# A change to a kernel

A Trainium2 kernel in Tile for eight cores. Each change is traced through the code before it is run; then its result is given, and at the end why.

## The inputs

From the reference program:

~~~python
kernel_name = 'mk_adaln_d1_jaxref_r4_17a8f1'
_drawn_inputs = setup_float32
def setup_float32(seed: int=0):
    np.random.seed(seed)
    _w = jnp.asarray
    def _L0_attn_setup():
        import jax, jax.numpy as jnp
        import numpy as np
        B, S, D_MODEL, D_K = (4, 512, 256, 1)
        D_QKV = D_MODEL * D_K
        MASK_NEG = -9000000000000000.0
        def _scaled_dot_product_attention(q, k, v):
            d_k = k.shape[-1]
            scores = jnp.einsum('bqd,bkd->bqk', q, k) / jnp.sqrt(jnp.float32(d_k))
            scores = jnp.triu(scores, k=0)
            scores = jnp.where(scores == 0, MASK_NEG, scores)
            attn = jax.nn.softmax(scores, axis=-1)
            return jnp.einsum('bqk,bkd->bqd', attn, v)
        key = jax.random.key(0)
        kx, kw = jax.random.split(key)
        x = jax.random.normal(kx, (B, S, D_MODEL), dtype=jnp.float32)
        W = jax.random.normal(kw, (D_MODEL, 3 * D_QKV), dtype=jnp.float32) * (1.0 / np.sqrt(D_MODEL))
        return {'x': x, 'W': W}
    _L0_attn_in = _L0_attn_setup()
    def _L0_ffn_setup():
        import jax, jax.numpy as jnp
        import numpy as np
        TOP_K = 2
        key = jax.random.key(0)
        k1, k2, k3, k4, k5 = jax.random.split(key, 5)
        B, S, D, F, E = (2, 256, 256, 512, 8)
        return {'x': jax.random.normal(k1, (B, S, D), dtype=jnp.float32), 'router_kernel_DE': jax.random.normal(k2, (D, E), dtype=jnp.float32) * 0.02, 'kernel_gating_EDF': jax.random.normal(k3, (E, D, F), dtype=jnp.float32) * 0.02, 'kernel_up_EDF': jax.random.normal(k4, (E, D, F), dtype=jnp.float32) * 0.02, 'kernel_down_EFD': jax.random.normal(k5, (E, F, D), dtype=jnp.float32) * 0.02}
    _L0_ffn_in = _L0_ffn_setup()
    _L0_c = _w((lambda *s: np.random.randn(*s).astype(np.float32) * 0.05)(4, 256))
    _L0_wmod = _w((lambda *s: np.random.randn(*s).astype(np.float32) * 0.05)(256, 6 * 256) * 256 ** (-0.5))
    _d = {'L0_attn_x': _L0_attn_in['x'], 'L0_attn_W': _L0_attn_in['W'], 'L0_ffn_router_kernel_DE': _L0_ffn_in['router_kernel_DE'], 'L0_ffn_kernel_gating_EDF': _L0_ffn_in['kernel_gating_EDF'], 'L0_ffn_kernel_up_EDF': _L0_ffn_in['kernel_up_EDF'], 'L0_ffn_kernel_down_EFD': _L0_ffn_in['kernel_down_EFD'], 'L0_c': _L0_c, 'L0_wmod': _L0_wmod}
    _x0 = _d['L0_attn_x']
    _d['L0_attn_x'] = jax.random.normal(jax.random.fold_in(jax.random.key(0), 1), (4, 1024, 256), dtype=_x0.dtype)
    del _x0
    return _d
def setup_float32(seed=0):
    import zlib
    import numpy as np
    out = dict(_drawn_inputs(seed))
    spreads = {}
    factors = {'L0_ffn_router_kernel_DE': 8.0,
     'L0_ffn_kernel_gating_EDF': 8.0,
     'L0_ffn_kernel_up_EDF': 8.0,
     'L0_ffn_kernel_down_EFD': 8.0}
    for name, (base, spread) in spreads.items():
        noise = np.random.default_rng([zlib.crc32(name.encode()), seed]).standard_normal(out[name].shape)
        drawn = base * np.exp(spread * noise) if base else spread * noise
        out[name] = jnp.asarray(drawn.astype(out[name].dtype))
    for name, factor in factors.items():
        out[name] = (out[name] * factor).astype(out[name].dtype)
    return out
def setup_inputs():
    return {k: jnp.asarray(v).astype(jnp.bfloat16) for k, v in setup_float32(0).items()}
~~~

## The kernel

This version passes the check below.

~~~python
import concourse.bass as bass
import concourse.tile as tile
from concourse import mybir
from concourse.masks import make_identity
BF = mybir.dt.bfloat16
F32 = mybir.dt.float32
U32 = mybir.dt.uint32
ALU = mybir.AluOpType
ACT = mybir.ActivationFunctionType
AX = mybir.AxisListType
NEG = -9.0e15
CAP = 96
def input_shard_spec():
    return {
        "L0_attn_x": (("core_a", "core_b"), None, None),
        "L0_c": (("core_a", "core_b"), None),
    }
def kernel(tc, ins, outs):
    nc = tc.nc
    x = ins["L0_attn_x"]
    W = ins["L0_attn_W"]
    R = ins["L0_ffn_router_kernel_DE"]
    Kg = ins["L0_ffn_kernel_gating_EDF"]
    Ku = ins["L0_ffn_kernel_up_EDF"]
    Kd = ins["L0_ffn_kernel_down_EFD"]
    cin = ins["L0_c"]
    Wm = ins["L0_wmod"]
    out = outs[0]
    pid = nc.partition_id()
    half = pid % 2
    ET = mybir.EngineType
    with (
        tc.sbuf_pool(name="const", bufs=1) as cp,
        tc.sbuf_pool(name="work", bufs=2) as wp,
        tc.psum_pool(name="ps", bufs=3) as pp,
        tc.psum_pool(name="ps2", bufs=2) as pp2,
        tc.psum_pool(name="ps3", bufs=1) as pp3,
    ):
        xk = cp.tile([128, 4, 2, 256], BF, name="xk")
        xv = x[0].rearrange("(t p two) d -> p t two d", p=128, two=2)
        cT = cp.tile([128, 2], BF, name="cT")
        Wmt = cp.tile([128, 2, 1536], BF, name="Wmt")
        Wmv = Wm.rearrange("(t p) f -> p t f", p=128)
        Wt = cp.tile([128, 2, 768], BF, name="Wt")
        Wv_ = W.rearrange("(t p) f -> p t f", p=128)
        nc.sync.dma_start(out=xk[:, 2:4], in_=xv[:, 2:4])
        with nc.allow_non_contiguous_dma(reason="small column load"):
            nc.scalar.dma_start(out=cT[:], in_=cin[0].rearrange("(t p) -> p t", p=128))
        nc.sync.dma_start(out=Wt[:, :, 0:512], in_=Wv_[:, :, 0:512])
        nc.sync.dma_start(out=Wmt[:, :, 0:512], in_=Wmv[:, :, 0:512])
        nc.sync.dma_start(out=xk[:, 0:2], in_=xv[:, 0:2])
        nc.sync.dma_start(out=Wmt[:, :, 512:768], in_=Wmv[:, :, 512:768])
        nc.sync.dma_start(out=Wt[:, :, 512:768], in_=Wv_[:, :, 512:768])
        nc.sync.dma_start(out=Wmt[:, :, 768:1536], in_=Wmv[:, :, 768:1536])
        Rt = cp.tile([128, 2, 8], BF, name="Rt")
        nc.sync.dma_start(out=Rt[:], in_=R.rearrange("(t p) e -> p t e", p=128))
        Kgt = cp.tile([128, 8, 2, 512], BF, name="Kgt")
        Kut = cp.tile([128, 8, 2, 512], BF, name="Kut")
        Kdt = cp.tile([128, 8, 4, 256], BF, name="Kdt")
        for e in range(8):
            nc.sync.dma_start(out=Kgt[:, e], in_=Kg[e].rearrange("(t p) f -> p t f", p=128))
            nc.sync.dma_start(out=Kut[:, e], in_=Ku[e].rearrange("(t p) f -> p t f", p=128))
            nc.sync.dma_start(out=Kdt[:, e], in_=Kd[e].rearrange("(t p) f -> p t f", p=128))
        nc.scalar.preload_act_table_set("natural_log_exp_and_others")
        eps = cp.tile([128, 1], F32, name="eps")
        nc.vector.memset(eps[:], 1e-5)
        ident = cp.tile([128, 128], BF, name="ident")
        make_identity(nc, ident[:])
        tri = cp.tile([128, 130], BF, name="tri")
        nc.gpsimd.memset(tri[:], 0.0)
        nc.gpsimd.affine_select(
            out=tri[:], in_=tri[:], pattern=[[1, 130]], compare_op=ALU.is_ge,
            fill=NEG, base=-1, channel_multiplier=-1,
        )
        identf = cp.tile([128, 128], F32, name="identf")
        make_identity(nc, identf[:])
        cumL = cp.tile([128, 128], BF, name="cumL")
        nc.gpsimd.memset(cumL[:], 1.0)
        nc.gpsimd.affine_select(
            out=cumL[:], in_=cumL[:], pattern=[[1, 128]], compare_op=ALU.is_gt,
            fill=0.0, base=0, channel_multiplier=-1,
        )
        onesb = cp.tile([128, 128], BF, name="onesb")
        nc.gpsimd.memset(onesb[:], 1.0)
        io8 = cp.tile([128, 8], F32, name="io8")
        nc.gpsimd.iota(io8[:], pattern=[[1, 8]], base=0, channel_multiplier=0, allow_small_or_imprecise_dtypes=True)
        ioS = cp.tile([128, CAP, 8], BF, name="ioS")
        nc.gpsimd.iota(ioS[:], pattern=[[1, CAP], [0, 8]], base=1, channel_multiplier=0, allow_small_or_imprecise_dtypes=True)
        nhalf = cp.tile([128, 8], F32, name="nhalf")
        nc.gpsimd.memset(nhalf[:], -0.5)
        ecst = cp.tile([128, 16], F32, name="ecst")
        nc.gpsimd.memset(ecst[:], 2.718281828459045)
        sc = cp.tile([128, 2], F32, name="sc")
        scb = cp.tile([128, 2], BF, name="scb")
        scB = cp.tile([128, 2, 128], BF, name="scB")
        modc = cp.tile([128, 8], F32, name="modc")
        SA, CA, SB, CB = 0, 2, 4, 6
        def mod_cols(pair, gs):
            ps = pp.tile([128, 512], F32, name="modc_ps", tag="mm")
            for m, g in enumerate(gs):
                for dt in range(2):
                    for kt in range(2):
                        nc.tensor.matmul(
                            ps[:, m * 2 + dt : m * 2 + dt + 1],
                            lhsT=Wmt[:, kt, g * 256 + dt * 128 : g * 256 + dt * 128 + 128],
                            rhs=scb[:, kt : kt + 1], start=(kt == 0), stop=(kt == 1),
                        )
            o = pair * 4
            nc.vector.tensor_copy(out=modc[:, o : o + 2], in_=ps[:, 0:2])
            nc.vector.tensor_scalar_add(modc[:, o + 2 : o + 4], ps[:, 2:4], 1.0)
        st1 = cp.tile([128, 4, 6], F32, name="st1")
        rs1 = cp.tile([128, 4, 2], F32, name="rs1")
        n1 = cp.tile([128, 4, 2, 256], BF, name="n1")
        nT = cp.tile([128, 2, 4, 256], BF, name="nT")
        def bn1(t):
            nc.vector.bn_stats(out=st1[:, t], in_=xk[:, t].rearrange("p j d -> p d j"))
        def rstd1(t0):
            sv6 = st1[:, t0 : t0 + 2].rearrange("p t (j k) -> p t j k", k=3)
            nc.scalar.activation(out=rs1[:, t0 : t0 + 2], in_=sv6[:, :, :, 2], func=ACT.Ln, bias=eps[:], scale=1.0 / 256)
            nc.scalar.activation(out=rs1[:, t0 : t0 + 2], in_=rs1[:, t0 : t0 + 2], func=ACT.Exp, scale=-0.5)
        def norm1(t):
            for j in range(2):
                nc.vector.tensor_scalar(out=n1[:, t, j], in0=xk[:, t, j], scalar1=st1[:, t, 3 * j + 1 : 3 * j + 2],
                                        scalar2=rs1[:, t, j : j + 1], op0=ALU.subtract, op1=ALU.mult)
        def nT_pe(g):
            tps = []
            for dt in range(2):
                tp = pp.tile([128, 512], BF, name="tp", tag="mm")
                for jj in range(4):
                    nc.tensor.transpose(tp[:, jj * 128 : jj * 128 + 128],
                                        n1[:, 2 * g + jj // 2, jj % 2, dt * 128 : dt * 128 + 128], ident[:])
                tps.append(tp)
            return tps
        def nT_ev(g, tps):
            for dt in range(2):
                dst = nT[:, dt, 2 * g : 2 * g + 2].rearrange("p a b -> p (a b)")
                if dt == 0:
                    nc.scalar.copy(out=dst, in_=tps[dt][:])
                else:
                    nc.vector.tensor_copy(out=dst, in_=tps[dt][:])
        wT = cp.tile([128, 2, 2, 256], BF, name="wT")
        cas = cp.tile([128, 2], F32, name="cas")
        sab = cp.tile([128, 2], BF, name="sab")
        M1 = cp.tile([128, 2, 256], BF, name="M1")
        q0 = cp.tile([128, 2], BF, name="q0")
        g0c = cp.tile([128, 2], F32, name="g0c")
        GT = cp.tile([128, 2, 4, 128], BF, name="GT")
        mask = cp.tile([128, 256], BF, name="mask")
        def G_pe(g):
            gps = pp.tile([128, 512], F32, name="gps", tag="mm")
            for d2 in range(2):
                for d1 in range(2):
                    nc.tensor.matmul(gps[:, d2 * 256 : d2 * 256 + 256], lhsT=M1[:, d1, d2 * 128 : d2 * 128 + 128],
                                     rhs=nT[:, d1, 2 * g : 2 * g + 2, bass.ds(half * 128, 128)],
                                     start=(d1 == 0), stop=(d1 == 1))
            return gps
        def G_ev(g, gps):
            for d2 in range(2):
                dst = GT[:, d2, 2 * g : 2 * g + 2].rearrange("p a b -> p (a b)")
                src = gps[:, d2 * 256 : d2 * 256 + 256]
                if d2 == 0:
                    nc.scalar.activation(out=dst, in_=src, func=ACT.Identity, scale=modc[:, CA + d2 : CA + d2 + 1],
                                         bias=g0c[:, d2 : d2 + 1])
                else:
                    nc.vector.tensor_scalar(out=dst, in0=src, scalar1=modc[:, CA + d2 : CA + d2 + 1],
                                            scalar2=g0c[:, d2 : d2 + 1], op0=ALU.mult, op1=ALU.add)
        gab = cp.tile([128, 512], F32, name="gab")
        gw = cp.tile([128, 256], F32, name="gw")
        def gate_pe(g):
            gp = pp.tile([128, 512], F32, name="gp", tag="mm")
            for kt in range(2):
                nc.tensor.matmul(gp[:, 0:256], lhsT=scB[:, kt], rhs=Wmt[:, kt, g * 256 : g * 256 + 256],
                                 start=(kt == 0), stop=(kt == 1))
            return gp
        def gate_ev(k, gp):
            dst = gab[:, k * 256 : k * 256 + 256]
            nc.vector.tensor_scalar(out=gw[:], in0=gp[:, 0:256], scalar1=0.0, scalar2=-1.0e30, op0=ALU.is_lt, op1=ALU.mult)
            nc.vector.scalar_tensor_tensor(out=gw[:], in0=gp[:, 0:256], scalar=0.25, in1=gw[:], op0=ALU.max, op1=ALU.add)
            nc.vector.scalar_tensor_tensor(out=dst, in0=gp[:, 0:256], scalar=-0.25, in1=gw[:], op0=ALU.min, op1=ALU.max)
        Wv = cp.tile([128, 2, 256], BF, name="Wv")
        sv = cp.tile([128, 256], F32, name="sv")
        xr = cp.tile([128, 4, 256], F32, name="xr")
        saB = cp.tile([128, 2, 128], BF, name="saB")
        Rf = cp.tile([128, 2, 8], F32, name="Rf")
        Rc = cp.tile([128, 2, 8], F32, name="Rc")
        bR = cp.tile([128, 8], F32, name="bR")
        sbB = cp.tile([128, 2, 128], F32, name="sbB")
        o256 = cp.tile([128, 128], F32, name="o256")
        nc.gpsimd.memset(o256[:], 1.0 / 256.0)
        def sv_pe():
            sv_ps = pp.tile([128, 512], F32, name="sv_ps", tag="mm")
            for dt in range(2):
                nc.tensor.matmul(sv_ps[:, 0:256], lhsT=saB[:, dt], rhs=Wt[:, dt, 512:768], start=(dt == 0), stop=(dt == 1))
            return sv_ps
        def sv_ev(sv_ps):
            nc.vector.tensor_tensor(out=sv[:], in0=sv_ps[:, 0:256], in1=gab[:, 0:256], op=ALU.mult)
            for t in (2, 3, 0, 1):
                nc.gpsimd.tensor_tensor(out=xr[:, t], in0=xk[:, t, bass.ds(half, 1), :].squeeze(1), in1=sv[:], op=ALU.add)
        def Wv_ev():
            for dt in range(2):
                nc.vector.scalar_tensor_tensor(out=Wv[:, dt], in0=Wt[:, dt, 512:768], scalar=modc[:, CA + dt : CA + dt + 1],
                                               in1=gab[:, 0:256], op0=ALU.mult, op1=ALU.mult)
        def router_pool():
            nc.gpsimd.tensor_copy(out=Rf[:], in_=Rt[:])
            nc.gpsimd.tensor_tensor(out=Rc[:], in0=Rf[:], in1=modc[:, CB : CB + 2].unsqueeze(2).to_broadcast([128, 2, 8]),
                                    op=ALU.mult)
            nc.gpsimd.tensor_copy(out=sbB[:], in_=modc[:, SB : SB + 2].unsqueeze(2).to_broadcast([128, 2, 128]))
        def router_pe():
            r_ps = pp.tile([128, 512], F32, name="r_ps", tag="mm")
            for dt in range(2):
                nc.tensor.matmul(r_ps[:, 0:8], lhsT=o256[:], rhs=Rc[:, dt], start=(dt == 0), stop=(dt == 1))
            for dt in range(2):
                nc.tensor.matmul(r_ps[:, 8:16], lhsT=sbB[:, dt], rhs=Rf[:, dt], start=(dt == 0), stop=(dt == 1))
            nc.vector.tensor_tensor(out=Rc[:], in0=Rc[:], in1=r_ps[:, 0:8].unsqueeze(1).to_broadcast([128, 2, 8]),
                                    op=ALU.subtract)
            nc.vector.tensor_copy(out=bR[:], in_=r_ps[:, 8:16])
        PT = cp.tile([128, 8, 512], BF, name="PT")
        rsum = cp.tile([128, 4], F32, name="rsum")
        x2 = cp.tile([128, 4, 256], F32, name="x2")
        UT = cp.tile([128, 2, 512], BF, name="UT")
        nTf = nT[:].rearrange("p a t k -> p a (t k)")
        def S_pe(t):
            nk = 1024 - 256 * t
            S = pp2.tile([128, 1024], F32, name="S", tag="S")
            for c0 in range(0, nk, 512):
                cw = min(512, nk - c0)
                for kt in range(2):
                    nc.tensor.matmul(S[:, c0 : c0 + cw], lhsT=GT[:, kt, t],
                                     rhs=nTf[:, kt, 256 * t + c0 : 256 * t + c0 + cw],
                                     start=(kt == 0), stop=(kt == 1 and c0 > 0))
                if c0 == 0:
                    nc.tensor.matmul(S[:, 0:256], lhsT=ident[:], rhs=mask[:], start=False, stop=True)
            return S
        def S_max(t, S):
            nk = 1024 - 256 * t
            nm = wp.tile([128, 1], F32, name="nm", bufs=4)
            nc.vector.tensor_reduce(out=nm[:], in_=S[:, 0:nk], axis=AX.X, op=ALU.max, negate=True)
            return nm
        def S_exp(t, S, nm):
            nk = 1024 - 256 * t
            P = wp.tile([128, 1024], BF, name="P")
            sm = wp.tile([128, 1], F32, name="sm", bufs=4)
            nc.scalar.activation(out=P[:, 0:nk], in_=S[:, 0:nk], func=ACT.Exp, bias=nm[:], scale=1.0, accum_out=sm[:])
            return P, sm
        def PT_pe(t, P, j0):
            nk = 1024 - 256 * t
            jn = min(4, nk // 128 - j0)
            tp = pp.tile([128, 512], BF, name="tpP", tag="mm")
            for jj in range(jn):
                nc.tensor.transpose(tp[:, jj * 128 : jj * 128 + 128], P[:, (j0 + jj) * 128 : (j0 + jj) * 128 + 128], ident[:])
            return tp, jn
        def PT_ev(t, j0, r, eng):
            tp, jn = r
            o = PT[:, 2 * t + j0 : 2 * t + j0 + jn, t * 128 : t * 128 + 128]
            i = tp[:, 0 : jn * 128].rearrange("p (a b) -> p a b", b=128)
            if eng == "v":
                nc.vector.tensor_copy(out=o, in_=i)
            else:
                nc.scalar.copy(out=o, in_=i)
        def rsum_ev(t, sm):
            nc.vector.reciprocal(rsum[:, t : t + 1], sm[:])
        def U_pe(g):
            ups = pp.tile([128, 512], F32, name="ups", tag="mm")
            js = [j for j in range(7, 4 * g + 1, -1)] + [4 * g + 1, 4 * g]
            for dt in range(2):
                for i, j in enumerate(js):
                    w = 256 if j >= 4 * g + 2 else 128
                    nc.tensor.matmul(ups[:, dt * 256 : dt * 256 + w], lhsT=n1[:, j // 2, j % 2, dt * 128 : dt * 128 + 128],
                                     rhs=PT[:, j, 256 * g : 256 * g + w], start=(i == 0), stop=(i == len(js) - 1))
            return ups
        def U_ev(g, ups):
            nc.scalar.copy(out=UT[:, 0, 256 * g : 256 * g + 256], in_=ups[:, 0:256])
            nc.vector.tensor_copy(out=UT[:, 1, 256 * g : 256 * g + 256], in_=ups[:, 256:512])
        def O_pe(g):
            ops = pp.tile([128, 512], F32, name="ops", tag="mm")
            for i in range(2):
                t = 2 * g + i
                for dt in range(2):
                    nc.tensor.matmul(ops[:, i * 256 : i * 256 + 256], lhsT=UT[:, dt, t * 128 : t * 128 + 128],
                                     rhs=Wv[:, dt], start=(dt == 0), stop=(dt == 1))
            return ops
        def O_ev(g, ops):
            for i in range(2):
                t = 2 * g + i
                nc.vector.scalar_tensor_tensor(out=x2[:, t], in0=ops[:, i * 256 : i * 256 + 256],
                                               scalar=rsum[:, t : t + 1], in1=xr[:, t], op0=ALU.mult, op1=ALU.add)
        st = {}
        def route(g, on_act):
            x2g = x2[:, 2 * g : 2 * g + 2]
            xT = cp.tile([128, 2, 256], F32, name=f"xT_{g}")
            tps = []
            for dt in range(2):
                tp = pp.tile([128, 512], F32, name="tp2", tag="mm")
                for i in range(2):
                    nc.tensor.transpose(tp[:, i * 128 : i * 128 + 128], x2[:, 2 * g + i, dt * 128 : dt * 128 + 128], identf[:])
                tps.append(tp)
            s6 = cp.tile([128, 6], F32, name=f"s6_{g}")
            nc.vector.bn_stats(out=s6[:], in_=x2g.rearrange("p j d -> p d j"))
            rs = cp.tile([128, 2], F32, name=f"rs_{g}")
            var = s6[:].rearrange("p (j k) -> p j k", k=3)[:, :, 2]
            if not on_act:
                nc.vector.tensor_scalar(out=rs[:], in0=var, scalar1=1.0 / 256, scalar2=1e-5, op0=ALU.mult, op1=ALU.add)
                nc.gpsimd.tensor_tensor(out=rs[:], in0=rs[:], in1=nhalf[:, 0:2], op=ALU.pow)
            nc.scalar.copy(out=xT[:, 0], in_=tps[0][:, 0:256])
            nc.vector.tensor_copy(out=xT[:, 1], in_=tps[1][:, 0:256])
            if on_act:
                nc.scalar.activation(out=rs[:], in_=var, func=ACT.Ln, bias=eps[:], scale=1.0 / 256)
                nc.scalar.activation(out=rs[:], in_=rs[:], func=ACT.Exp, scale=-0.5)
            yield 0
            lg_ps = pp.tile([128, 512], F32, name="lg_ps", tag="mm")
            for i in range(2):
                for dt in range(2):
                    nc.tensor.matmul(lg_ps[:, i * 8 : i * 8 + 8], lhsT=xT[:, dt, i * 128 : i * 128 + 128], rhs=Rc[:, dt],
                                     start=(dt == 0), stop=(dt == 1))
            lg = cp.tile([128, 2, 8], F32, name=f"lg_{g}")
            mx = cp.tile([128, 2, 8], F32, name=f"mx_{g}")
            ix = cp.tile([128, 2, 8], U32, name=f"ix_{g}")
            for i in range(2):
                nc.vector.scalar_tensor_tensor(out=lg[:, i], in0=lg_ps[:, i * 8 : i * 8 + 8], scalar=rs[:, i : i + 1],
                                               in1=bR[:], op0=ALU.mult, op1=ALU.add)
            for i in range(2):
                nc.vector.max(out=mx[:, i], in_=lg[:, i])
            for i in range(2):
                nc.vector.max_index(out=ix[:, i], in_max=mx[:, i], in_values=lg[:, i])
            oh = cp.tile([128, 2, 2, 8], BF, name=f"oh_{g}")
            nc.vector.tensor_tensor(out=oh[:], in0=io8[:].unsqueeze(1).unsqueeze(1).to_broadcast([128, 2, 2, 8]),
                                    in1=ix[:, :, 0:2].unsqueeze(3).to_broadcast([128, 2, 2, 8]), op=ALU.is_equal)
            mk = cp.tile([128, 2, 8], BF, name=f"mk_{g}")
            nc.vector.tensor_tensor(out=mk[:], in0=oh[:, :, 0], in1=oh[:, :, 1], op=ALU.add)
            dl = cp.tile([128, 2, 8], F32, name=f"dl_{g}")
            nc.vector.tensor_tensor(out=dl[:], in0=mx[:], in1=mx[:, :, 0:1].to_broadcast([128, 2, 8]), op=ALU.subtract)
            pe = cp.tile([128, 2, 8], F32, name=f"pe_{g}")
            if on_act:
                nc.scalar.activation(out=pe[:], in_=dl[:], func=ACT.Exp)
            else:
                nc.gpsimd.tensor_tensor(out=pe[:].rearrange("p a b -> p (a b)"), in0=ecst[:],
                                        in1=dl[:].rearrange("p a b -> p (a b)"), op=ALU.pow)
            n2b = cp.tile([128, 2, 256], BF, name=f"n2b_{g}")
            for i in range(2):
                nc.vector.tensor_scalar(out=n2b[:, i], in0=x2[:, 2 * g + i], scalar1=s6[:, 3 * i + 1 : 3 * i + 2],
                                        scalar2=rs[:, i : i + 1], op0=ALU.subtract, op1=ALU.mult)
            yield 1
            pos = pp.tile([128, 512], F32, name="pos", tag="mm")
            nc.tensor.matmul(pos[:, 0:8], lhsT=cumL[:], rhs=mk[:, 0], start=True, stop=True)
            nc.tensor.matmul(pos[:, 8:16], lhsT=onesb[:], rhs=mk[:, 0], start=True, stop=False)
            nc.tensor.matmul(pos[:, 8:16], lhsT=cumL[:], rhs=mk[:, 1], start=False, stop=True)
            selv = cp.tile([128, 2, 8], BF, name=f"selv_{g}")
            nc.vector.scalar_tensor_tensor(out=selv[:].rearrange("p a b -> p (a b)"), in0=pos[:, 0:16], scalar=1.0,
                                           in1=mk[:].rearrange("p a b -> p (a b)"), op0=ALU.add, op1=ALU.mult)
            sel = cp.tile([128, 2, CAP, 8], BF, name=f"sel_{g}")
            for i in range(2):
                nc.vector.tensor_tensor(out=sel[:, i], in0=ioS[:],
                                        in1=selv[:, i].unsqueeze(1).to_broadcast([128, CAP, 8]), op=ALU.is_equal)
            yield 2
            XT = cp.tile([128, 2, 8, CAP], BF, name=f"XT_{g}")
            for eh in range(2):
                for dt in range(2):
                    xp = pp.tile([128, 512], F32, name="xp", tag="mm")
                    for i in range(2):
                        nc.tensor.matmul(xp[:, 0 : 4 * CAP], lhsT=n2b[:, i, dt * 128 : dt * 128 + 128],
                                         rhs=sel[:, i, :, 4 * eh : 4 * eh + 4].rearrange("p s e -> p e s"),
                                         start=(i == 0), stop=(i == 1))
                    dst = XT[:, dt, 4 * eh : 4 * eh + 4].rearrange("p a b -> p (a b)")
                    if dt == 0:
                        nc.scalar.activation(out=dst, in_=xp[:, 0 : 4 * CAP], func=ACT.Identity,
                                             scale=modc[:, CB + dt : CB + dt + 1], bias=modc[:, SB + dt : SB + dt + 1])
                    else:
                        nc.vector.tensor_scalar(out=dst, in0=xp[:, 0 : 4 * CAP], scalar1=modc[:, CB + dt : CB + dt + 1],
                                                scalar2=modc[:, SB + dt : SB + dt + 1], op0=ALU.mult, op1=ALU.add)
            dp = cp.tile([128, 2], F32, name=f"dp_{g}")
            ps = cp.tile([128, 2], F32, name=f"ps_{g}")
            nc.vector.tensor_reduce(out=ps[:], in_=pe[:], axis=AX.X, op=ALU.add)
            nc.vector.reciprocal(ps[:], ps[:])
            nc.vector.tensor_tensor(out=dp[:], in0=pe[:, :, 1], in1=pe[:, :, 0], op=ALU.subtract)
            nc.vector.tensor_tensor(out=dp[:], in0=dp[:], in1=ps[:], op=ALU.mult)
            if on_act:
                nc.scalar.activation(out=dp[:], in_=dp[:], func=ACT.Exp)
            else:
                nc.gpsimd.tensor_tensor(out=dp[:], in0=ecst[:, 0:2], in1=dp[:], op=ALU.pow)
            yield 3
            w12 = cp.tile([128, 2, 2], F32, name=f"w12_{g}")
            nc.vector.tensor_scalar_add(ps[:], dp[:], 1.0)
            nc.vector.reciprocal(w12[:, :, 0], ps[:])
            nc.vector.tensor_tensor(out=w12[:, :, 1], in0=w12[:, :, 0], in1=dp[:], op=ALU.mult)
            wt = cp.tile([128, 2, 8], BF, name=f"wt_{g}")
            wv = cp.tile([128, 2, 2, 8], F32, name=f"wv_{g}")
            nc.vector.tensor_tensor(out=wv[:], in0=oh[:], in1=w12[:].unsqueeze(3).to_broadcast([128, 2, 2, 8]), op=ALU.mult)
            nc.vector.tensor_tensor(out=wt[:], in0=wv[:, :, 0], in1=wv[:, :, 1], op=ALU.add)
            sT = cp.tile([CAP, 8, 2, 128], BF, name=f"sT_{g}")
            for eq in range(2):
                tp = pp.tile([CAP, 4, 2, 128], BF, name="tpS", tag="mm")
                for e in range(4):
                    for i in range(2):
                        nc.tensor.transpose(tp[:, e, i], sel[:, i, :, 4 * eq + e], ident[:])
                nc.vector.tensor_copy(out=sT[:, 4 * eq : 4 * eq + 4], in_=tp[:])
            ws_ps = pp.tile([128, 512], F32, name="ws_ps", tag="mm")
            for e in range(8):
                for i in range(2):
                    nc.tensor.matmul(ws_ps[0:CAP, e : e + 1], lhsT=sel[:, i, :, e], rhs=wt[:, i, e : e + 1],
                                     start=(i == 0), stop=(i == 1))
            ws = cp.tile([CAP, 8], F32, name=f"ws_{g}")
            nc.vector.tensor_copy(out=ws[:], in_=ws_ps[0:CAP, 0:8])
            st[g] = (XT, sT, ws)
            yield 4
        ob = cp.tile([128, 2, 2, 256], BF, name="ob")
        accs = {}
        def up_proj(g, e):
            XT = st[g][0]
            gu = pp2.tile([128, 2, 512], F32, name="gu", tag="S")
            for m, K in ((0, Kgt), (1, Kut)):
                for f in range(4):
                    for dt in range(2):
                        nc.tensor.matmul(gu[:, m, f * CAP : f * CAP + CAP], lhsT=K[:, e, dt, f * 128 : f * 128 + 128],
                                         rhs=XT[:, dt, e], start=(dt == 0), stop=(dt == 1))
            sg = wp.tile([128, 4 * CAP], BF, name="sg", bufs=3)
            nc.scalar.activation(out=sg[:], in_=gu[:, 0, 0 : 4 * CAP], func=ACT.Silu)
            fu = wp.tile([128, 4, CAP], BF, name="fu", bufs=3)
            nc.vector.tensor_tensor(out=fu[:].rearrange("p a b -> p (a b)"), in0=sg[:], in1=gu[:, 1, 0 : 4 * CAP], op=ALU.mult)
            return fu
        def down_proj(g, e, fu):
            ws = st[g][2]
            yp = pp.tile([128, 512], F32, name="yp", tag="mm")
            for f in range(4):
                nc.tensor.matmul(yp[0:CAP, 0:256], lhsT=fu[:, f], rhs=Kdt[:, e, f], start=(f == 0), stop=(f == 3))
            ys = wp.tile([CAP, 256], BF, name="ys", bufs=3)
            nc.vector.scalar_tensor_tensor(out=ys[:], in0=yp[0:CAP, 0:256], scalar=ws[:, e : e + 1],
                                           in1=gab[0:CAP, 256:512], op0=ALU.mult, op1=ALU.mult)
            return ys
        def scatter(g, e, ys):
            sT = st[g][1]
            if e == 0:
                accs[g] = pp3.tile([128, 512], F32, name="acc", tag="acc")
            acc = accs[g]
            for i in range(2):
                nc.tensor.matmul(acc[:, i * 256 : i * 256 + 256], lhsT=sT[:, e, i], rhs=ys[:],
                                 start=(e == 0 and i == 0), stop=(e == 7 and i == 1), skip_group_check=True)
        every = [cp.tile([128, 8, 512], BF, name=f"every{g}") for g in range(2)]
        def finish_group(g):
            nc.vector.tensor_tensor(out=ob[:, g].rearrange("p a b -> p (a b)"), in0=accs[g][:],
                                    in1=x2[:, 2 * g : 2 * g + 2].rearrange("p a b -> p (a b)"), op=ALU.add)
        def send(g):
            with tc.collective(replica_groups=[list(range(8))], shared_outs=[every[g][:]], sems=1) as cc:
                (recv,) = cc.sems
                inc = cc.remote_dma_broadcast_einops(
                    every[g][:], ob[:, g].rearrange("p a b -> p (a b)"), remote_sem=recv, repeat="R p f -> S p R f")
                cc.wait_inc(recv, inc, acquire=[every[g][:]])
            for b in range(4):
                ov = out[b].rearrange("(t r two) d -> r two t d", r=128, two=2)
                for hh in range(2):
                    eng = nc.sync if hh == 0 or g == 1 else nc.scalar
                    eng.dma_start(out=ov[:, hh, 2 * g : 2 * g + 2],
                                  in_=every[g][:, 2 * b + hh].rearrange("p (t d) -> p t d", t=2))
        with tc.manual_schedule(engines={ET.PE, ET.DVE, ET.Activation}):
            wpss = []
            for w in range(2):
                wps = pp.tile([128, 512], BF, name="wps", tag="mm")
                for ft in range(2):
                    for dt in range(2):
                        nc.tensor.transpose(
                            wps[:, ft * 256 + dt * 128 : ft * 256 + dt * 128 + 128],
                            Wt[:, dt, w * 256 + ft * 128 : w * 256 + ft * 128 + 128], ident[:],
                        )
                wpss.append(wps)
            nc.scalar.activation(out=sc[:], in_=cT[:], func=ACT.Exp, scale=-1.0)
            bn1(3)
            nc.vector.tensor_scalar_add(sc[:], sc[:], 1.0)
            bn1(2)
            nc.vector.reciprocal(sc[:], sc[:])
            nc.vector.tensor_tensor(out=scb[:], in0=sc[:], in1=cT[:], op=ALU.mult)
            nc.vector.tensor_copy(out=scB[:], in_=scb[:].unsqueeze(2).to_broadcast([128, 2, 128]))
            rstd1(2)
            norm1(3)
            for w in range(2):
                nc.scalar.copy(out=wT[:, w].rearrange("p a b -> p (a b)"), in_=wpss[w][:])
            norm1(2)
            mod_cols(0, (0, 1))
            nc.vector.tensor_scalar_mul(cas[:], modc[:, CA : CA + 2], 1.0 / 16.0)
            nc.vector.tensor_copy(out=sab[:], in_=modc[:, SA : SA + 2])
            M_ps = pp.tile([128, 512], F32, name="M_ps", tag="mm")
            for dt in range(2):
                for ft in range(2):
                    nc.tensor.matmul(
                        M_ps[:, dt * 256 : dt * 256 + 256],
                        lhsT=wT[:, 0, ft, dt * 128 : dt * 128 + 128], rhs=wT[:, 1, ft, :],
                        start=(ft == 0), stop=(ft == 1),
                    )
            tps = nT_pe(1)
            q_ps = pp2.tile([128, 1024], F32, name="q_ps", tag="S")
            for ft in range(2):
                for dt in range(2):
                    nc.tensor.matmul(q_ps[:, ft : ft + 1], lhsT=Wt[:, dt, ft * 128 : ft * 128 + 128], rhs=sab[:, dt : dt + 1],
                                     start=(dt == 0), stop=(dt == 1))
            for dt in range(2):
                nc.scalar.activation(out=M1[:, dt], in_=M_ps[:, dt * 256 : dt * 256 + 256], func=ACT.Copy,
                                     scale=cas[:, dt : dt + 1])
            nc.vector.tensor_copy(out=saB[:], in_=sab[:].unsqueeze(2).to_broadcast([128, 2, 128]))
            nc.vector.tensor_copy(out=mask[:, 0:128], in_=tri[:, bass.ds(1 - half, 128)])
            nc.vector.tensor_copy(out=mask[:, 128:256], in_=tri[:, 1:129])
            nT_ev(1, tps)
            nc.vector.tensor_scalar_mul(q0[:], q_ps[:, 0:2], 1.0 / 16.0)
            for d2 in range(2):
                for ft in range(2):
                    nc.tensor.matmul(q_ps[:, 512 + d2 : 512 + d2 + 1], lhsT=wT[:, 1, ft, d2 * 128 : d2 * 128 + 128],
                                     rhs=q0[:, ft : ft + 1], start=(ft == 0), stop=(ft == 1))
            gps1 = G_pe(1)
            bn1(1)
            nc.vector.tensor_tensor(out=g0c[:], in0=q_ps[:, 512:514], in1=modc[:, CA : CA + 2], op=ALU.mult)
            bn1(0)
            gp = gate_pe(2)
            G_ev(1, gps1)
            rstd1(0)
            S3 = S_pe(3)
            S2 = S_pe(2)
            svp = sv_pe()
            gate_ev(0, gp)
            nm3 = S_max(3, S3)
            P3, sm3 = S_exp(3, S3, nm3)
            nm2 = S_max(2, S2)
            P2, sm2 = S_exp(2, S2, nm2)
            norm1(1)
            pt3 = PT_pe(3, P3, 0)
            PT_ev(3, 0, pt3, "v")
            norm1(0)
            pt2 = PT_pe(2, P2, 0)
            rsum_ev(3, sm3)
            sv_ev(svp)
            PT_ev(2, 0, pt2, "v")
            rsum_ev(2, sm2)
            tps = nT_pe(0)
            Wv_ev()
            ups1 = U_pe(1)
            U_ev(1, ups1)
            nT_ev(0, tps)
            ops1 = O_pe(1)
            gps0 = G_pe(0)
            O_ev(1, ops1)
            G_ev(0, gps0)
            r1 = route(1, True)
            mod_cols(1, (3, 4))
            router_pool()
            next(r1)
            S1 = S_pe(1)
            router_pe()
            next(r1)
            S0 = S_pe(0)
            nm1 = S_max(1, S1)
            P1, sm1 = S_exp(1, S1, nm1)
            next(r1)
            nm0 = S_max(0, S0)
            P0, sm0 = S_exp(0, S0, nm0)
            pa = PT_pe(1, P1, 0)
            pb = PT_pe(1, P1, 4)
            PT_ev(1, 0, pa, "v")
            PT_ev(1, 4, pb, "v")
            rsum_ev(1, sm1)
            next(r1)
            pa = PT_pe(0, P0, 0)
            PT_ev(0, 0, pa, "v")
            pb = PT_pe(0, P0, 4)
            PT_ev(0, 4, pb, "v")
            rsum_ev(0, sm0)
            next(r1)
            tasks = [(g, e) for g in (1, 0) for e in range(8)]
            fus, yss = {}, {}
            r0 = route(0, False)
            hold = {}
            def side(s):
                if s == 0:
                    hold["u"] = U_pe(0)
                    U_ev(0, hold["u"])
                    gate_ev(1, gate_pe(5))
                elif s == 1:
                    O_ev(0, O_pe(0))
                elif s in (2, 3, 4, 5, 6):
                    next(r0)
            for s in range(18):
                if s < 16:
                    fus[s] = up_proj(*tasks[s], )
                if 1 <= s < 17:
                    yss[s - 1] = down_proj(*tasks[s - 1], fus.pop(s - 1))
                if s >= 2:
                    scatter(*tasks[s - 2], yss.pop(s - 2))
                if s == 9:
                    finish_group(1)
                side(s)
            finish_group(0)
        send(1)
        send(0)
~~~

## The check

Each version is built for the chip and then run in the instruction-level simulator with its race detector on. The run must end, and the outputs must be finite and agree with the reference within bounds. A version can fail by a data race, a semaphore race, a deadlock, NaN or inf, wrong values, a read of memory that it has not written, or a refusal by the build. The simulator fills memory that was never written with NaN and refuses most reads of bytes that still belong to an earlier tile. Tile gives a tile its slot at its first write; tiles of one tag take their slots in the order in which the code first writes them, while other ready work may be reordered; a deadlock over slots is found when the kernel is built.

## Change 1, to the kernel above

~~~diff
--- before.py
+++ after.py
@@ -62,6 +62,8 @@
             nc.sync.dma_start(out=Kut[:, e], in_=Ku[e].rearrange("(t p) f -> p t f", p=128))
             nc.sync.dma_start(out=Kdt[:, e], in_=Kd[e].rearrange("(t p) f -> p t f", p=128))
         nc.scalar.preload_act_table_set("natural_log_exp_and_others")
+        wz = cp.tile([128, 512], BF, name="wz")
+        nc.vector.memset(wz[:], 0.0)
         eps = cp.tile([128, 1], F32, name="eps")
         nc.vector.memset(eps[:], 1e-5)
         ident = cp.tile([128, 128], BF, name="ident")
@@ -84,8 +86,8 @@
         nc.gpsimd.memset(onesb[:], 1.0)
         io8 = cp.tile([128, 8], F32, name="io8")
         nc.gpsimd.iota(io8[:], pattern=[[1, 8]], base=0, channel_multiplier=0, allow_small_or_imprecise_dtypes=True)
-        ioS = cp.tile([128, CAP, 8], BF, name="ioS")
-        nc.gpsimd.iota(ioS[:], pattern=[[1, CAP], [0, 8]], base=1, channel_multiplier=0, allow_small_or_imprecise_dtypes=True)
+        ioS = cp.tile([128, CAP], BF, name="ioS")
+        nc.gpsimd.iota(ioS[:], pattern=[[1, CAP]], base=1, channel_multiplier=0, allow_small_or_imprecise_dtypes=True)
         nhalf = cp.tile([128, 8], F32, name="nhalf")
         nc.gpsimd.memset(nhalf[:], -0.5)
         ecst = cp.tile([128, 16], F32, name="ecst")
@@ -96,7 +98,7 @@
         modc = cp.tile([128, 8], F32, name="modc")
         SA, CA, SB, CB = 0, 2, 4, 6
         def mod_cols(pair, gs):
-            ps = pp.tile([128, 512], F32, name="modc_ps", tag="mm")
+            ps = pp3.tile([128, 512], F32, name="modc_ps", tag="acc")
             for m, g in enumerate(gs):
                 for dt in range(2):
                     for kt in range(2):
@@ -147,17 +149,19 @@
         GT = cp.tile([128, 2, 4, 128], BF, name="GT")
         mask = cp.tile([128, 256], BF, name="mask")
         def G_pe(g):
-            gps = pp.tile([128, 512], F32, name="gps", tag="mm")
+            gps = []
             for d2 in range(2):
+                gp = pp.tile([128, 512], F32, name="gps", tag="mm")
                 for d1 in range(2):
-                    nc.tensor.matmul(gps[:, d2 * 256 : d2 * 256 + 256], lhsT=M1[:, d1, d2 * 128 : d2 * 128 + 128],
+                    nc.tensor.matmul(gp[:, 0:256], lhsT=M1[:, d1, d2 * 128 : d2 * 128 + 128],
                                      rhs=nT[:, d1, 2 * g : 2 * g + 2, bass.ds(half * 128, 128)],
                                      start=(d1 == 0), stop=(d1 == 1))
+                gps.append(gp)
             return gps
         def G_ev(g, gps):
             for d2 in range(2):
                 dst = GT[:, d2, 2 * g : 2 * g + 2].rearrange("p a b -> p (a b)")
-                src = gps[:, d2 * 256 : d2 * 256 + 256]
+                src = gps[d2][:, 0:256]
                 if d2 == 0:
                     nc.scalar.activation(out=dst, in_=src, func=ACT.Identity, scale=modc[:, CA + d2 : CA + d2 + 1],
                                          bias=g0c[:, d2 : d2 + 1])
@@ -167,7 +171,7 @@
         gab = cp.tile([128, 512], F32, name="gab")
         gw = cp.tile([128, 256], F32, name="gw")
         def gate_pe(g):
-            gp = pp.tile([128, 512], F32, name="gp", tag="mm")
+            gp = pp3.tile([128, 512], F32, name="gp", tag="acc")
             for kt in range(2):
                 nc.tensor.matmul(gp[:, 0:256], lhsT=scB[:, kt], rhs=Wmt[:, kt, g * 256 : g * 256 + 256],
                                  start=(kt == 0), stop=(kt == 1))
@@ -188,7 +192,7 @@
         o256 = cp.tile([128, 128], F32, name="o256")
         nc.gpsimd.memset(o256[:], 1.0 / 256.0)
         def sv_pe():
-            sv_ps = pp.tile([128, 512], F32, name="sv_ps", tag="mm")
+            sv_ps = pp3.tile([128, 512], F32, name="sv_ps", tag="acc")
             for dt in range(2):
                 nc.tensor.matmul(sv_ps[:, 0:256], lhsT=saB[:, dt], rhs=Wt[:, dt, 512:768], start=(dt == 0), stop=(dt == 1))
             return sv_ps
@@ -206,7 +210,7 @@
                                     op=ALU.mult)
             nc.gpsimd.tensor_copy(out=sbB[:], in_=modc[:, SB : SB + 2].unsqueeze(2).to_broadcast([128, 2, 128]))
         def router_pe():
-            r_ps = pp.tile([128, 512], F32, name="r_ps", tag="mm")
+            r_ps = pp3.tile([128, 512], F32, name="r_ps", tag="acc")
             for dt in range(2):
                 nc.tensor.matmul(r_ps[:, 0:8], lhsT=o256[:], rhs=Rc[:, dt], start=(dt == 0), stop=(dt == 1))
             for dt in range(2):
@@ -260,17 +264,19 @@
         def rsum_ev(t, sm):
             nc.vector.reciprocal(rsum[:, t : t + 1], sm[:])
         def U_pe(g):
-            ups = pp.tile([128, 512], F32, name="ups", tag="mm")
+            ups = []
             js = [j for j in range(7, 4 * g + 1, -1)] + [4 * g + 1, 4 * g]
             for dt in range(2):
+                up = pp.tile([128, 512], F32, name="ups", tag="mm")
                 for i, j in enumerate(js):
                     w = 256 if j >= 4 * g + 2 else 128
-                    nc.tensor.matmul(ups[:, dt * 256 : dt * 256 + w], lhsT=n1[:, j // 2, j % 2, dt * 128 : dt * 128 + 128],
+                    nc.tensor.matmul(up[:, 0:w], lhsT=n1[:, j // 2, j % 2, dt * 128 : dt * 128 + 128],
                                      rhs=PT[:, j, 256 * g : 256 * g + w], start=(i == 0), stop=(i == len(js) - 1))
+                ups.append(up)
             return ups
         def U_ev(g, ups):
-            nc.scalar.copy(out=UT[:, 0, 256 * g : 256 * g + 256], in_=ups[:, 0:256])
-            nc.vector.tensor_copy(out=UT[:, 1, 256 * g : 256 * g + 256], in_=ups[:, 256:512])
+            nc.scalar.copy(out=UT[:, 0, 256 * g : 256 * g + 256], in_=ups[0][:, 0:256])
+            nc.vector.tensor_copy(out=UT[:, 1, 256 * g : 256 * g + 256], in_=ups[1][:, 0:256])
         def O_pe(g):
             ops = pp.tile([128, 512], F32, name="ops", tag="mm")
             for i in range(2):
@@ -344,13 +350,18 @@
             nc.tensor.matmul(pos[:, 0:8], lhsT=cumL[:], rhs=mk[:, 0], start=True, stop=True)
             nc.tensor.matmul(pos[:, 8:16], lhsT=onesb[:], rhs=mk[:, 0], start=True, stop=False)
             nc.tensor.matmul(pos[:, 8:16], lhsT=cumL[:], rhs=mk[:, 1], start=False, stop=True)
-            selv = cp.tile([128, 2, 8], BF, name=f"selv_{g}")
-            nc.vector.scalar_tensor_tensor(out=selv[:].rearrange("p a b -> p (a b)"), in0=pos[:, 0:16], scalar=1.0,
-                                           in1=mk[:].rearrange("p a b -> p (a b)"), op0=ALU.add, op1=ALU.mult)
-            sel = cp.tile([128, 2, CAP, 8], BF, name=f"sel_{g}")
-            for i in range(2):
-                nc.vector.tensor_tensor(out=sel[:, i], in0=ioS[:],
-                                        in1=selv[:, i].unsqueeze(1).to_broadcast([128, CAP, 8]), op=ALU.is_equal)
+            selv = cp.tile([128, 2, 8, 2], BF, name=f"selv_{g}")
+            nc.vector.scalar_tensor_tensor(out=selv[:].rearrange("p a b c -> p (a b) c"),
+                                           in0=pos[:, 0:16].unsqueeze(2).to_broadcast([128, 16, 2]), scalar=1.0,
+                                           in1=mk[:].rearrange("p a b -> p (a b)").unsqueeze(2).to_broadcast([128, 16, 2]),
+                                           op0=ALU.add, op1=ALU.mult)
+            sel = cp.tile([128, 2, 8, CAP], BF, name=f"sel_{g}")
+            for eh in range(2):
+                for i in range(2):
+                    nc.vector.tensor_tensor(
+                        out=sel[:, i, 4 * eh : 4 * eh + 4].rearrange("p e (s two) -> p e s two", two=2),
+                        in0=ioS[:].rearrange("p (s two) -> p s two", two=2).unsqueeze(1).to_broadcast([128, 4, CAP // 2, 2]),
+                        in1=selv[:, i, 4 * eh : 4 * eh + 4].unsqueeze(2).to_broadcast([128, 4, CAP // 2, 2]), op=ALU.is_equal)
             yield 2
             XT = cp.tile([128, 2, 8, CAP], BF, name=f"XT_{g}")
             for eh in range(2):
@@ -358,7 +369,7 @@
                     xp = pp.tile([128, 512], F32, name="xp", tag="mm")
                     for i in range(2):
                         nc.tensor.matmul(xp[:, 0 : 4 * CAP], lhsT=n2b[:, i, dt * 128 : dt * 128 + 128],
-                                         rhs=sel[:, i, :, 4 * eh : 4 * eh + 4].rearrange("p s e -> p e s"),
+                                         rhs=sel[:, i, 4 * eh : 4 * eh + 4],
                                          start=(i == 0), stop=(i == 1))
                     dst = XT[:, dt, 4 * eh : 4 * eh + 4].rearrange("p a b -> p (a b)")
                     if dt == 0:
@@ -391,12 +402,12 @@
                 tp = pp.tile([CAP, 4, 2, 128], BF, name="tpS", tag="mm")
                 for e in range(4):
                     for i in range(2):
-                        nc.tensor.transpose(tp[:, e, i], sel[:, i, :, 4 * eq + e], ident[:])
+                        nc.tensor.transpose(tp[:, e, i], sel[:, i, 4 * eq + e], ident[:])
                 nc.vector.tensor_copy(out=sT[:, 4 * eq : 4 * eq + 4], in_=tp[:])
             ws_ps = pp.tile([128, 512], F32, name="ws_ps", tag="mm")
             for e in range(8):
                 for i in range(2):
-                    nc.tensor.matmul(ws_ps[0:CAP, e : e + 1], lhsT=sel[:, i, :, e], rhs=wt[:, i, e : e + 1],
+                    nc.tensor.matmul(ws_ps[0:CAP, e : e + 1], lhsT=sel[:, i, e], rhs=wt[:, i, e : e + 1],
                                      start=(i == 0), stop=(i == 1))
             ws = cp.tile([CAP, 8], F32, name=f"ws_{g}")
             nc.vector.tensor_copy(out=ws[:], in_=ws_ps[0:CAP, 0:8])
@@ -450,7 +461,12 @@
                     eng = nc.sync if hh == 0 or g == 1 else nc.scalar
                     eng.dma_start(out=ov[:, hh, 2 * g : 2 * g + 2],
                                   in_=every[g][:, 2 * b + hh].rearrange("p (t d) -> p t d", t=2))
+        def spin(n, cols=512):
+            wps = pp3.tile([128, 512], F32, name="spin", tag="acc")
+            for _ in range(n):
+                nc.tensor.matmul(wps[:, 0:cols], lhsT=wz[:, 0:128], rhs=wz[:, 0:cols], start=True, stop=True)
         with tc.manual_schedule(engines={ET.PE, ET.DVE, ET.Activation}):
+            spin(8)
             wpss = []
             for w in range(2):
                 wps = pp.tile([128, 512], BF, name="wps", tag="mm")
@@ -474,6 +490,7 @@
                 nc.scalar.copy(out=wT[:, w].rearrange("p a b -> p (a b)"), in_=wpss[w][:])
             norm1(2)
             mod_cols(0, (0, 1))
+            spin(2)
             nc.vector.tensor_scalar_mul(cas[:], modc[:, CA : CA + 2], 1.0 / 16.0)
             nc.vector.tensor_copy(out=sab[:], in_=modc[:, SA : SA + 2])
             M_ps = pp.tile([128, 512], F32, name="M_ps", tag="mm")
@@ -485,7 +502,7 @@
                         start=(ft == 0), stop=(ft == 1),
                     )
             tps = nT_pe(1)
-            q_ps = pp2.tile([128, 1024], F32, name="q_ps", tag="S")
+            q_ps = pp3.tile([128, 512], F32, name="q_ps", tag="acc")
             for ft in range(2):
                 for dt in range(2):
                     nc.tensor.matmul(q_ps[:, ft : ft + 1], lhsT=Wt[:, dt, ft * 128 : ft * 128 + 128], rhs=sab[:, dt : dt + 1],
@@ -493,73 +510,74 @@
             for dt in range(2):
                 nc.scalar.activation(out=M1[:, dt], in_=M_ps[:, dt * 256 : dt * 256 + 256], func=ACT.Copy,
                                      scale=cas[:, dt : dt + 1])
-            nc.vector.tensor_copy(out=saB[:], in_=sab[:].unsqueeze(2).to_broadcast([128, 2, 128]))
-            nc.vector.tensor_copy(out=mask[:, 0:128], in_=tri[:, bass.ds(1 - half, 128)])
-            nc.vector.tensor_copy(out=mask[:, 128:256], in_=tri[:, 1:129])
             nT_ev(1, tps)
             nc.vector.tensor_scalar_mul(q0[:], q_ps[:, 0:2], 1.0 / 16.0)
             for d2 in range(2):
                 for ft in range(2):
-                    nc.tensor.matmul(q_ps[:, 512 + d2 : 512 + d2 + 1], lhsT=wT[:, 1, ft, d2 * 128 : d2 * 128 + 128],
+                    nc.tensor.matmul(q_ps[:, 8 + d2 : 9 + d2], lhsT=wT[:, 1, ft, d2 * 128 : d2 * 128 + 128],
                                      rhs=q0[:, ft : ft + 1], start=(ft == 0), stop=(ft == 1))
             gps1 = G_pe(1)
-            bn1(1)
-            nc.vector.tensor_tensor(out=g0c[:], in0=q_ps[:, 512:514], in1=modc[:, CA : CA + 2], op=ALU.mult)
-            bn1(0)
+            nc.vector.tensor_copy(out=mask[:, 0:128], in_=tri[:, bass.ds(1 - half, 128)])
+            nc.vector.tensor_copy(out=mask[:, 128:256], in_=tri[:, 1:129])
+            nc.vector.tensor_copy(out=saB[:], in_=sab[:].unsqueeze(2).to_broadcast([128, 2, 128]))
+            nc.vector.tensor_tensor(out=g0c[:], in0=q_ps[:, 8:10], in1=modc[:, CA : CA + 2], op=ALU.mult)
             gp = gate_pe(2)
             G_ev(1, gps1)
-            rstd1(0)
             S3 = S_pe(3)
             S2 = S_pe(2)
+            gate_ev(0, gp)
             svp = sv_pe()
-            gate_ev(0, gp)
             nm3 = S_max(3, S3)
             P3, sm3 = S_exp(3, S3, nm3)
             nm2 = S_max(2, S2)
             P2, sm2 = S_exp(2, S2, nm2)
-            norm1(1)
+            Wv_ev()
+            mod_cols(1, (3, 4))
+            router_pool()
             pt3 = PT_pe(3, P3, 0)
             PT_ev(3, 0, pt3, "v")
-            norm1(0)
+            sv_ev(svp)
             pt2 = PT_pe(2, P2, 0)
+            PT_ev(2, 0, pt2, "v")
             rsum_ev(3, sm3)
-            sv_ev(svp)
-            PT_ev(2, 0, pt2, "v")
             rsum_ev(2, sm2)
-            tps = nT_pe(0)
-            Wv_ev()
+            bn1(1)
             ups1 = U_pe(1)
             U_ev(1, ups1)
+            router_pe()
+            ops1 = O_pe(1)
+            bn1(0)
+            rstd1(0)
+            O_ev(1, ops1)
+            r1 = route(1, True)
+            next(r1)
+            norm1(1)
+            next(r1)
+            norm1(0)
+            tps = nT_pe(0)
+            next(r1)
             nT_ev(0, tps)
-            ops1 = O_pe(1)
+            next(r1)
             gps0 = G_pe(0)
-            O_ev(1, ops1)
             G_ev(0, gps0)
-            r1 = route(1, True)
-            mod_cols(1, (3, 4))
-            router_pool()
-            next(r1)
             S1 = S_pe(1)
-            router_pe()
-            next(r1)
-            S0 = S_pe(0)
             nm1 = S_max(1, S1)
             P1, sm1 = S_exp(1, S1, nm1)
-            next(r1)
+            S0 = S_pe(0)
             nm0 = S_max(0, S0)
             P0, sm0 = S_exp(0, S0, nm0)
+            next(r1)
             pa = PT_pe(1, P1, 0)
             pb = PT_pe(1, P1, 4)
             PT_ev(1, 0, pa, "v")
             PT_ev(1, 4, pb, "v")
             rsum_ev(1, sm1)
-            next(r1)
             pa = PT_pe(0, P0, 0)
             PT_ev(0, 0, pa, "v")
             pb = PT_pe(0, P0, 4)
             PT_ev(0, 4, pb, "v")
             rsum_ev(0, sm0)
-            next(r1)
+            gate_ev(1, gate_pe(5))
             tasks = [(g, e) for g in (1, 0) for e in range(8)]
             fus, yss = {}, {}
             r0 = route(0, False)
@@ -568,7 +586,6 @@
                 if s == 0:
                     hold["u"] = U_pe(0)
                     U_ev(0, hold["u"])
-                    gate_ev(1, gate_pe(5))
                 elif s == 1:
                     O_ev(0, O_pe(0))
                 elif s in (2, 3, 4, 5, 6):
~~~

### Trace

1. The diff, hunk by hunk.
- `wz` [128, 512] BF, memset on DVE.
- `ioS` shrinks to [128, CAP].
- `mod_cols`, `gate_pe`, `sv_pe` and `router_pe` move from `pp` tag "mm" (3 slots) to `pp3` tag "acc" (1 slot).
- `G_pe` and `U_pe` use two "mm" tiles instead of one, each at columns from 0; `G_ev` and `U_ev` follow.
- `selv` becomes [128, 2, 8, 2] and `sel` [128, 2, 8, CAP]; four compares write `sel`; the xp matmul, sT transposes and ws matmuls index the new layout.
- `spin` is new: tag "acc", matmuls of `wz`; `spin(8)` and `spin(2)` are called.
- `q_ps` becomes [128, 512], tag "acc", with the second result at columns 8:10.
- The body is reordered: mask/saB copies later, `gate_ev(0, gp)` ahead of `sv_pe`, `mod_cols(1, ...)` and `router_pool` ahead of `sv_ev`, the group 0 norm work later, `gate_ev(1, gate_pe(5))` ahead of the expert loop.

2. Does PSUM still fit? "mm" takes 3 banks, "S" 2 slots of 4 KiB = 4 banks, "acc" 1 bank. The sum is 8, and the Trainium skill's PSUM page gives 8 banks per partition. It fits, with one bank for the whole "acc" chain.

3. Who writes `wz`, and are the spin operands legal? `nc.vector.memset(wz[:], 0.0)` covers all 512 columns before `spin(8)`. `lhsT=wz[:, 0:128]` and `rhs=wz[:, 0:512]` give [128, 512] fp32, exactly one bank. Nothing reads the result; the tile's only accessors are PE matmuls, so its release depends on PE alone.

4. Is the new `sel` the same selection? For eh=0, i=0 the output is [128, 4, 48, 2]; `ioS` viewed as [128, 48, 2] is broadcast over 4 experts; `selv[:, i, 0:4]` is [128, 4, 2] broadcast over 48 in the third place. Element (e, s, two) compares 2s+two+1 with `selv[e]`. For eh=1 the experts are 4 to 7. The `selv` write expands 16 positions to [128, 16, 2], equal copies. The positions are small integers; `ioS` ends at 96, exact in bf16. The readers take `sel[:, i, 4 * eh : 4 * eh + 4]`, [128, 4, 96] = 384 columns in e-then-s order, as the old rearrange gave. `sel[:, i, e]` is [128, 96] for transposes and ws. Values hold.

5. Do the split `U_pe` tiles accumulate correctly? For g=1, js = 7, 6, 5, 4: 7 and 6 write 0:256 and then 5 and 4 write 0:128. The first carries start, and one group is open per bank. For g=0, js runs 7 to 2 at width 256, then 1 and 0 at 128. The sums match the old ones.

6. Does `q_ps` in one bank race? PE writes columns 0:2, DVE reads them into `q0`, and PE then writes column 8 with `rhs=q0[...]`. That matmul needs `q0`, so it follows the DVE read. The start flag clears written bits of columns 0:2 too, but nothing accumulates there again. The read of `q_ps[:, 8:10]` into `g0c` follows both matmul groups. Closed.

7. Now the "acc" chain, first trips. Written order: spin, modc_ps (pair 0), spin, q_ps, gp (gate 2), sv_ps, modc_ps (pair 1), r_ps, gp (gate 5), acc of group 1, acc of group 0. One slot means each first write must wait for the last use of the tile before it. The engines PE, DVE and Activation stand in `tc.manual_schedule`, so the question is whether each such use precedes, on its engine, whatever depends on the new tile.
- modc_ps(0): the spin has no reader.
- second spin: the two DVE writes to `modc` must finish; they need only the matmuls before. Fine.
- q_ps: after that spin; `sab` comes from DVE after `modc`. Fine.
- gp (gate 2): waits for `g0c` on DVE, whose inputs are `q_ps` and `modc`. DVE reaches it after the mask and saB copies, which need no later PE work. Fine.

8. sv_ps: PE reaches `svp = sv_pe()` after `S_pe(2)`. It waits for `gate_ev(0, gp)` on DVE, now just behind `G_ev(1, gps1)`. Nothing ahead of it needs sv_ps. Closed by the new position of `gate_ev(0, gp)`.

9. modc_ps (pair 1): its matmul must wait for the last reader of sv_ps. The only reader is in `sv_ev`: `nc.vector.tensor_tensor(out=sv[:], in0=sv_ps[:, 0:256], ...)`. The written order is `Wv_ev()`, `mod_cols(1, (3, 4))`, `router_pool()`, `pt3 = PT_pe(3, P3, 0)`, `PT_ev(3, 0, pt3, "v")`, `sv_ev(svp)`. On DVE this gives: two `Wv` products, `nc.vector.tensor_copy(out=modc[:, o : o + 2], in_=ps[:, 0:2])`, the `modc` add, the PT copy, and only then the `sv` multiply.

10. Does that close a cycle? The first pair 1 matmul on PE needs the slot, held by sv_ps until the DVE `sv` multiply. That multiply stands on DVE behind the `modc` copy. The copy reads the pair 1 tile and needs that matmul. So matmul waits on multiply, multiply on copy, copy on matmul. A second cycle runs through `PT_ev(3, ...)`, which precedes the multiply on DVE and needs the `pt3` transposes, behind the blocked matmuls on PE.

11. Could another order of ready work break it? The multiply has its data ready, so a free scheduler could lift it over the `modc` copy. The block names `ET.DVE` and `ET.PE` as manually scheduled, and their written order is what forms the cycle. The order of tiles in the tag cannot help: sv_ps is written before the pair 1 tile. Before the change the two tiles were in "mm", with three slots, and `sv_ev` stood ahead of `mod_cols(1, ...)`.

12. Remaining places. r_ps and gp (gate 5) come after their predecessors' readers. At s=9 `scatter` of task 7 is followed by `finish_group(1)`, and group 0's acc is first written at s=10. `nT_pe(0)` holds two "mm" slots while the third route stage takes one for `pos`, three in all, before `nT_ev(0, tps)`. These hold.

13. Weighing. Layout, PSUM size and accumulation close. The fault met first is the single "acc" slot: the pair 1 `mod_cols` is placed ahead of the only reader of sv_ps, a cycle between PE and DVE independent of timing under the written order. The forecast is a deadlock over slots, found when the kernel is built. The remaining doubt is how strictly the manual block keeps DVE order.

Verdict before the run: it deadlocks (chance of passing: 6 in 100).

### Result

The version deadlocked.

~~~text
concourse.bass_interp.DeadlockException: Deadlock detected!
Tile modc_ps_347 (needed by I-348, InstMatmult from kernel.py::105) is waiting for a slot of tag 'acc' of pool 'ps3' (bufs=1); all of that tag's slots are held by sv_ps_332.
If the tiles on a line above must be live at the same time, raise bufs= for their tag or give some of them another tag.
Core 0, ins I-349, InstMatmult from kernel.py::105 deadlocked waiting for instruction I-348, InstMatmult from kernel.py::105 to start in instruction I-349
Core 0, ins I-350, InstMatmult from kernel.py::105 deadlocked waiting for instruction I-349, InstMatmult from kernel.py::105 to start in instruction I-350
Core 0, ins I-354, InstMatmult from kernel.py::105 deadlocked waiting for instruction I-353, InstMatmult from kernels/tile_own_1
~~~

## Trying a fix

Steps 9 and 10 found this fault. The message's `modc_ps_347`, needed by I-348, is the pair 1 tile, and `sv_ps_332` holds the one slot of 'acc'. A repair must put the only `sv_ps` reader, inside `sv_ev(svp)`, ahead of `mod_cols(1, (3, 4))`; the message is cut after I-350's line.

~~~diff
--- before.py
+++ after.py
@@ -533,9 +533,9 @@
             P2, sm2 = S_exp(2, S2, nm2)
             Wv_ev()
+            sv_ev(svp)
             mod_cols(1, (3, 4))
             router_pool()
             pt3 = PT_pe(3, P3, 0)
             PT_ev(3, 0, pt3, "v")
-            sv_ev(svp)
             pt2 = PT_pe(2, P2, 0)
             PT_ev(2, 0, pt2, "v")
~~~

The `sv` multiply needs only `sv_ps` and `gab`, both produced by earlier work, so it frees the slot before the pair 1 matmuls and their `modc` copy. Every later 'acc' tile follows its predecessor's reader, and walking the three 'mm' slots and two 'S' slots shows no cycle. PSUM stays at 8 banks. The remaining risk is a build refusal or wrong value in the new `selv` and `sel` patterns, which the deadlock could have hidden. Chance of passing: 90 in 100.

The patched version passed the check.

The pass confirms that `sv_ev(svp)` ahead of the pair 1 matmuls cures the fault for the check; the patched version was not run on a chip. "A repair must" is too strong: another tag for `sv_ps` is an untested place to mend. "the message is cut after I-350's line" is false: an I-354 line follows. Given up is placing the pair 1 matmuls ahead of the `sv` multiply.

## Why change 1 failed

A tile may take a held slot only after the holder's last use, here a read, so under a written engine order that use may not stand behind work that needs the new tile. The first half is what the message reports of `modc_ps_347` and `sv_ps_332`, the second follows from the order that `tc.manual_schedule` keeps. Before the change the three "mm" slots, and `sv_ev(svp)` written ahead of `mod_cols(1, (3, 4))`, protected these lines.

On a chip. The build stops while the instructions are being ordered, so no program exists and nothing reaches a chip.

The trace in hindsight. Steps 9 and 10 decided the case, and both hold.

Step 8 is false in "Closed by the new position of `gate_ev(0, gp)`": that call issues only DVE work and `sv_pe` only PE work, so swapping them changes neither engine's order. What closes it is that nothing ahead of `gate_ev` on DVE needs `sv_ps`, as the step also says.

The doubt in step 13, whether the manual block keeps DVE order strictly, is settled for this case: the written order held. The pass of the patched version agrees with the findings of steps 2 to 7 and 12 that no further fault stands there.

To carry over. When several PSUM tiles are moved to a one-slot tag inside a manually ordered block, list them in write order and check that no use of a tile, a write as well as a read, needs work that waits for the next tile, or stands behind such work on its engine. With n slots the same check applies between a tile and the slot's next holder.
